# A change to a kernel

A Trainium2 kernel in Tile. Each change is traced through the code before it is run; then its result is given, and at the end why.

## The reference

~~~python
import numpy as np
import jax
import jax.numpy as jnp
def _softmax(x, axis=-1):
    return jax.nn.softmax(x, axis=axis)
def _gelu(x):
    return jax.nn.gelu(x, approximate=True)
def _silu(x):
    return jax.nn.silu(x)
def _sigmoid(x):
    return jax.nn.sigmoid(x)
def _layernorm(x, axis=-1, eps=1e-05):
    m = jnp.mean(x, axis=axis, keepdims=True)
    v = jnp.var(x, axis=axis, keepdims=True)
    return (x - m) / jnp.sqrt(v + eps)
def _scatter_add(tgt, idx, src, axis=0):
    return tgt.at[idx].add(src)
def _segment_sum(src, seg, n):
    return jax.ops.segment_sum(src, seg, n)
kernel_name = 'mk_seq_preln_d1_jaxref_r8_99ad74'
def setup_inputs(seed: int=0):
    np.random.seed(seed)
    _w = jnp.asarray
    def _L0_attn_setup():
        import jax, jax.numpy as jnp
        import numpy as np
        import math
        HIDDEN = 512
        NUM_HEADS = 32
        HEAD_DIM = HIDDEN // NUM_HEADS
        SCALE = 1.0 / HEAD_DIM
        def _alibi_slopes(n_heads: int) -> np.ndarray:
            cp2 = 2 ** math.floor(math.log2(n_heads))
            base = 2 ** (-2 ** (-(math.log2(cp2) - 3)))
            slopes = base ** np.arange(1, cp2 + 1, dtype=np.float32)
            if cp2 != n_heads:
                extra_base = 2 ** (-2 ** (-(math.log2(2 * cp2) - 3)))
                n_rem = min(cp2, n_heads - cp2)
                extra = extra_base ** np.arange(1, 1 + 2 * n_rem, 2, dtype=np.float32)
                slopes = np.concatenate([slopes, extra])
            return slopes.astype(np.float32)
        key = jax.random.key(seed)
        k1, k2, k3, k4, k5 = jax.random.split(key, 5)
        B, S = (2, 256)
        return {'hidden_states': jax.random.normal(k1, (B, S, HIDDEN), dtype=jnp.float32), 'w_attn': jax.random.normal(k2, (HIDDEN, 3 * HIDDEN), dtype=jnp.float32) * 0.02, 'b_attn': jnp.zeros((3 * HIDDEN,), dtype=jnp.float32), 'w_proj': jax.random.normal(k3, (HIDDEN, HIDDEN), dtype=jnp.float32) * 0.02, 'b_proj': jnp.zeros((HIDDEN,), dtype=jnp.float32)}
    _L0_attn_in = _L0_attn_setup()
    def _L0_ffn_setup():
        import jax, jax.numpy as jnp
        import numpy as np
        HIDDEN = 512
        INTER = 1376
        key = jax.random.key(seed)
        k0, k1, k2, k3 = jax.random.split(key, 4)
        scale_h = 1.0 / np.sqrt(HIDDEN)
        scale_i = 1.0 / np.sqrt(INTER)
        return {'x': jax.random.normal(k0, (4, 32, HIDDEN), dtype=jnp.float32), 'w_gate': jax.random.normal(k1, (INTER, HIDDEN), dtype=jnp.float32) * scale_h, 'w_up': jax.random.normal(k2, (INTER, HIDDEN), dtype=jnp.float32) * scale_h, 'w_down': jax.random.normal(k3, (HIDDEN, INTER), dtype=jnp.float32) * scale_i}
    _L0_ffn_in = _L0_ffn_setup()
    _d = {'L0_attn_hidden_states': _L0_attn_in['hidden_states'], 'L0_attn_w_attn': _L0_attn_in['w_attn'], 'L0_attn_b_attn': _L0_attn_in['b_attn'], 'L0_attn_w_proj': _L0_attn_in['w_proj'], 'L0_attn_b_proj': _L0_attn_in['b_proj'], 'L0_ffn_w_gate': _L0_ffn_in['w_gate'], 'L0_ffn_w_up': _L0_ffn_in['w_up'], 'L0_ffn_w_down': _L0_ffn_in['w_down']}
    _x0 = _d['L0_attn_hidden_states']
    _d['L0_attn_hidden_states'] = jax.random.normal(jax.random.fold_in(jax.random.key(seed), 1), (4, 512, 512), dtype=_x0.dtype)
    del _x0
    return _d
def reference(L0_attn_hidden_states, L0_attn_w_attn, L0_attn_b_attn, L0_attn_w_proj, L0_attn_b_proj, L0_ffn_w_gate, L0_ffn_w_up, L0_ffn_w_down):
    def _L0_attn_ref(hidden_states, w_attn, b_attn, w_proj, b_proj):
        import jax, jax.numpy as jnp
        import numpy as np
        import math
        HIDDEN = 512
        NUM_HEADS = 32
        HEAD_DIM = HIDDEN // NUM_HEADS
        SCALE = 1.0 / HEAD_DIM
        def _alibi_slopes(n_heads: int) -> np.ndarray:
            cp2 = 2 ** math.floor(math.log2(n_heads))
            base = 2 ** (-2 ** (-(math.log2(cp2) - 3)))
            slopes = base ** np.arange(1, cp2 + 1, dtype=np.float32)
            if cp2 != n_heads:
                extra_base = 2 ** (-2 ** (-(math.log2(2 * cp2) - 3)))
                n_rem = min(cp2, n_heads - cp2)
                extra = extra_base ** np.arange(1, 1 + 2 * n_rem, 2, dtype=np.float32)
                slopes = np.concatenate([slopes, extra])
            return slopes.astype(np.float32)
        B, S, _ = hidden_states.shape
        H, D = (NUM_HEADS, HEAD_DIM)
        qkv = hidden_states @ w_attn + b_attn
        q, k, v = jnp.split(qkv, 3, axis=-1)
        q = q.reshape(B, S, H, D)
        k = k.reshape(B, S, H, D)
        v = v.reshape(B, S, H, D)
        scores = jnp.einsum('bqhd,bkhd->bhqk', q, k) * SCALE
        slopes = jnp.asarray(_alibi_slopes(H))
        pos = jnp.arange(S)
        rel = pos[None, :] - pos[:, None]
        bias = slopes[:, None, None] * rel[None, :, :]
        causal = rel <= 0
        scores = jnp.where(causal[None, None], scores + bias[None], -jnp.inf)
        attn = jax.nn.softmax(scores, axis=-1)
        out = jnp.einsum('bhqk,bkhd->bqhd', attn, v).reshape(B, S, HIDDEN)
        return out @ w_proj + b_proj
    def _L0_ffn_ref(x, w_gate, w_up, w_down):
        import jax, jax.numpy as jnp
        import numpy as np
        HIDDEN = 512
        INTER = 1376
        gate = jax.nn.silu(jnp.einsum('bsh,ih->bsi', x, w_gate))
        up = jnp.einsum('bsh,ih->bsi', x, w_up)
        return jnp.einsum('bsi,hi->bsh', gate * up, w_down)
    x = L0_attn_hidden_states
    x = x + _L0_attn_ref(_layernorm(x, axis=-1), L0_attn_w_attn, L0_attn_b_attn, L0_attn_w_proj, L0_attn_b_proj)
    x = x + _L0_ffn_ref(_layernorm(x, axis=-1), L0_ffn_w_gate, L0_ffn_w_up, L0_ffn_w_down)
    return x
_drawn_inputs = setup_inputs
def setup_inputs(seed=0):
    import zlib
    import numpy as np
    out = dict(_drawn_inputs(seed))
    spreads = {'L0_attn_b_attn': (0.0, 0.1), 'L0_attn_b_proj': (0.0, 0.1)}
    factors = {}
    for name, (base, spread) in spreads.items():
        noise = np.random.default_rng([zlib.crc32(name.encode()), seed]).standard_normal(out[name].shape)
        drawn = base * np.exp(spread * noise) if base else spread * noise
        out[name] = jnp.asarray(drawn.astype(out[name].dtype))
    for name, factor in factors.items():
        out[name] = (out[name] * factor).astype(out[name].dtype)
    return out
~~~

## The kernel

This version passes the check below. Lines that stand in the diff are not repeated here, as marked.

~~~python
from contextlib import ExitStack
import numpy as np
import concourse.bass as bass
import concourse.tile as tile
from concourse import mybir
from concourse.masks import make_identity
from concourse._compat import with_exitstack
F32 = mybir.dt.float32
FR = mybir.dt.float32r
BF = mybir.dt.bfloat16
AF = mybir.ActivationFunctionType
ALU = mybir.AluOpType
PSUM = bass.MemoryType.PSUM
DRAM = bass.MemoryType.DRAM
B, S, HID, H, D = 4, 512, 512, 32, 16
INTER = 1376
NIT = 11
EPS = 1e-5
SCALE = 1.0 / D
NT = S // 128
# ... lines 21 to 85 stand in the diff
            act.copy(hi, raw)
# ... lines 87 to 275 stand in the diff
        sp.dma_start(lc, u3[:, 16, :].rearrange("h (a q) -> h a q", a=16))
        rc = ph1.tile([128, 32], F32, tag="rc", bufs=2, name="rc")
        dve.reciprocal(rc, lc)
        rd = dr.tile([8, S], F32, tag="rd", bufs=2, name="rd")
        sp.dma_start(rd.rearrange("h (a q) -> (h a) q", a=16), rc)
# ... lines 281 to 398 stand in the diff
    return hi.astype(np.float32), (a.astype(np.float64) - hi).astype(np.float32)
def _constants():
    slopes = (np.float64(2.0 ** (-(2.0 ** -2))) ** np.arange(1, H + 1, dtype=np.float32)).astype(np.float32)
    hi, lo = _parts(slopes)
    pos = np.arange(S, dtype=np.float32) - 256.0
    c = np.zeros((4, 2, 2, 12, 2, 2, S), np.float32)
    at = np.arange(S) // 64
    for h in range(H):
        r = c[h // 8, h % 8 // 4, h % 2, :, h % 4 // 2]
        r[0, 0], r[0, 1] = hi[h], pos
        r[1, 0], r[1, 1] = -pos, hi[h]
        r[2, 0], r[2, 1] = lo[h], pos
        r[3, 0], r[3, 1] = -pos, lo[h]
        for n in range(1, 8):
            r[3 + n, 0], r[3 + n, 1] = at == n - 1, FAR * (at >= n)
        r[11, 1] = 1.0
    mask = np.zeros((128, S), np.float32)
    mask[:, S - 128 :] = np.where(np.arange(128)[None] > np.arange(128)[:, None], -1e30, 0.0)
    return c.reshape(4, 2, 2, 12, 4 * S), mask
def kernel(**inputs):
    import concourse.bacc as bacc
    from concourse.bass_utils import run_bass_kernel_spmd
    a = {n.split("_", 2)[2] if n.startswith("L0_attn") else n[3:]: np.asarray(v) for n, v in inputs.items()}
    x = a["hidden_states"].reshape(B * S, HID)
    w = a["w_attn"]
    wqk = w[:, : 2 * HID].reshape(NK, 128, 2, 4, 4, 2, D).transpose(3, 1, 0, 2, 5, 6, 4).reshape(4, 128, NK, 256)
    bqk = a["b_attn"][: 2 * HID].reshape(2, 4, 4, 2, D).transpose(3, 4, 2, 0, 1).reshape(128, 8)
    wg, wu = a["ffn_w_gate"].T, a["ffn_w_up"].T
    gu = np.stack([wg, wu]).reshape(2, NK, 128, INTER)
    wgu = gu[..., : 10 * 128].reshape(2, NK, 128, 10, 128).transpose(3, 2, 0, 1, 4).reshape(10, 128, 2 * NK, 128)
    wgul = gu[..., 10 * 128 :].transpose(2, 0, 1, 3).reshape(128, 2 * NK, INTER - 1280)
    cst, mask = _constants()
    arrays = {
        "x": x, "wqk": wqk, "wv": w[:, 2 * HID :], "bqk": bqk, "bv": a["b_attn"][None, 2 * HID :], "wp": a["w_proj"],
        "bp": a["b_proj"][None], "wgu": wgu, "wgul": wgul, "wd": a["ffn_w_down"].T, "cst": cst, "mask": mask,
    }
    arrays = {f"in_{n}": np.ascontiguousarray(v) for n, v in arrays.items()}
# ... lines 436 to 442 stand in the diff
~~~

## The check

Each version is built for the chip and then run in the instruction-level simulator with its race detector on. The run must end, and the outputs must be finite and agree with the reference within bounds. A version can fail by a data race, a semaphore race, a deadlock, NaN or inf, wrong values, a read of memory that it has not written, or a refusal by the build. The simulator fills memory that was never written with NaN and refuses most reads of bytes that still belong to an earlier tile. Tile gives a tile its slot at its first write; tiles of one tag take their slots in the order in which the code first writes them, while other ready work may be reordered; a deadlock over slots is found when the kernel is built.

## Change 1, to the kernel above

~~~diff
--- before.py
+++ after.py
@@ -21,65 +21,69 @@
 NK = HID // 128
 KA, KB = 52, 60
 FAR = -30000.0
+PRM = dict(av0=7.0, av1=10.8, av2=12.8, boff=0.3, mx=11.2, ld=10.25, ffn=311.0, ffs=10.0, pj3=331.0, h15=323.0, nb=5.0,
+           t4=11, xb=9, P=8)
 def f(ap):
     return ap.bitcast(F32)
 @with_exitstack
 def block_kernel(ctx, tc, x, wqk, wv, bqk, bv, wp, bp, wgu, wgul, wd, cst, mask, out):
     nc = tc.nc
-    pe, act, dve, pool, sp = nc.tensor, nc.scalar, nc.vector, nc.gpsimd, nc.sync
+    act, dve, pool, sp = nc.scalar, nc.vector, nc.gpsimd, nc.sync
+    def matmul(*args, **kw):
+        tc.keep_in_program_order(nc.tensor.matmul(*args, **kw))
+    def transpose(*args):
+        tc.keep_in_program_order(nc.tensor.transpose(*args))
     cp = ctx.enter_context(tc.tile_pool(name="cst", bufs=1))
     wb = ctx.enter_context(tc.tile_pool(name="wb", bufs=1))
     com = ctx.enter_context(tc.tile_pool(name="com", bufs=1))
     dr = ctx.enter_context(tc.tile_pool(name="dr", bufs=1, space=DRAM))
     ps = ctx.enter_context(tc.tile_pool(name="ps", bufs=1, space=PSUM))
-    def bank(tag, bufs):
-        return ps.tile([128, 512], F32, tag=tag, bufs=bufs, name=tag)
-    def b_mm():
-        return bank("mm", 2)
-    def b_sb():
-        return bank("sb", 3)
-    def b_pa():
-        return bank("pa", 2)
-    def b_av():
-        return bank("av", 1)
+    def bank():
+        return ps.tile([128, 512], F32, tag="bank", bufs=8, name="bank")
     ident = cp.tile([128, 128], F32, name="ident")
     make_identity(nc, ident)
     nhalf = cp.tile([128, NT], F32, name="nhalf")
     pool.memset(nhalf, -0.5)
-    def layer_norm(src, b, xnT):
-        xs = []
-        mv = com.tile([128, NT, 2], F32, tag="mv", bufs=2, name="mv")
-        for t in range(NT):
-            xt = com.tile([128, HID], F32, tag="x", bufs=4, name="xt")
+    def norm_steps(src, b, xs):
+        box = {}
+        def stats(t):
+            if t == 0:
+                box["mv"] = com.tile([128, NT, 2], F32, tag="mv", bufs=2, name="mv")
+            xt = com.tile([128, HID], F32, tag="x", bufs=PRM["xb"], name="xt")
             sp.dma_start(xt, src[b * S + t * 128 : b * S + (t + 1) * 128, :])
             st = com.tile([128, 6], F32, tag="bst", bufs=2, name="st")
             dve.bn_stats(st, xt)
-            dve.bn_aggr(mv[:, t, :], st)
+            dve.bn_aggr(box["mv"][:, t, :], st)
             xs.append(xt)
-        ve = com.tile([128, NT], F32, tag="ve", bufs=2, name="ve")
-        pool.tensor_scalar(ve, mv[:, :, 1], EPS, None, ALU.add)
-        r0 = com.tile([128, NT], F32, tag="r0", bufs=2, name="r0")
-        pool.tensor_tensor(r0, ve, nhalf, ALU.pow)
-        r1 = com.tile([128, NT], F32, tag="r1", bufs=2, name="r1")
-        dve.tensor_tensor(r1, r0, r0, ALU.mult)
-        dve.tensor_tensor(r1, r1, ve, ALU.mult)
-        dve.tensor_scalar(r1, r1, -0.5, 1.5, ALU.mult, ALU.add)
-        dve.tensor_tensor(r1, r1, r0, ALU.mult)
-        for t in range(NT):
-            dve.tensor_scalar(xs[t], xs[t], mv[:, t, 0:1], r1[:, t : t + 1], ALU.subtract, ALU.mult)
-        for k in range(NK):
-            p = b_mm()
+        def scale():
+            ve = com.tile([128, NT], F32, tag="ve", bufs=2, name="ve")
+            pool.tensor_scalar(ve, box["mv"][:, :, 1], EPS, None, ALU.add)
+            r0 = com.tile([128, NT], F32, tag="r0", bufs=2, name="r0")
+            pool.tensor_tensor(r0, ve, nhalf, ALU.pow)
+            r1 = com.tile([128, NT], F32, tag="r1", bufs=2, name="r1")
+            dve.tensor_tensor(r1, r0, r0, ALU.mult)
+            dve.tensor_tensor(r1, r1, ve, ALU.mult)
+            dve.tensor_scalar(r1, r1, -0.5, 1.5, ALU.mult, ALU.add)
+            dve.tensor_tensor(r1, r1, r0, ALU.mult)
+            box["r1"] = r1
+        def apply(t):
+            mv = box["mv"]
+            dve.tensor_scalar(xs[t], xs[t], mv[:, t, 0:1], box["r1"][:, t : t + 1], ALU.subtract, ALU.mult)
+        return [(stats, t) for t in range(NT)] + [(scale,)] + [(apply, t) for t in range(NT)]
+    def transposed(xs, xnT, ks=range(NK)):
+        for k in ks:
+            p = bank()
             for t in range(NT):
-                pe.transpose(p[:, t * 128 : (t + 1) * 128], xs[t][:, k * 128 : (k + 1) * 128], ident)
+                transpose(p[:, t * 128 : (t + 1) * 128], xs[t][:, k * 128 : (k + 1) * 128], ident)
             act.copy(xnT[k][:, 0, :], p)
             dve.tensor_tensor(xnT[k][:, 1, :], p, f(xnT[k][:, 0, :]), ALU.subtract)
     def xnT_tiles(pl):
-        return [pl.tile([128, 2, S], FR, tag="xnT", bufs=4, name="xnT") for _ in range(NK)]
+        return [pl.tile([128, 2, S], FR, tag="t4", bufs=PRM["t4"], name="xnT") for _ in range(NK)]
     def mm3(p, pairs):
         n = 0
         for (wh, wl), (xh, xl) in pairs:
             for a, c in ((wh, xh), (wh, xl), (wl, xh)):
-                pe.matmul(p, a, c, start=(n == 0), stop=(n == 3 * len(pairs) - 1))
+                matmul(p, a, c, start=(n == 0), stop=(n == 3 * len(pairs) - 1))
                 n += 1
     def split(hi, lo, raw, eng="dve"):
         if eng == "act":
@@ -87,189 +91,225 @@
         else:
             dve.tensor_copy(hi, raw)
         dve.tensor_tensor(lo, raw, f(hi), ALU.subtract)
-    def raw_tile(shape, src):
-        r = com.tile([128, 1024], F32, tag="raw", bufs=1, name="raw")
-        n = int(np.prod(shape[1:]))
-        v = r[: shape[0], :n]
-        if len(shape) == 3:
-            v = v.rearrange("p (a c) -> p a c", a=shape[1])
-        elif len(shape) == 4:
-            v = v.rearrange("p (a b c) -> p a b c", a=shape[1], b=shape[2])
+    def raw_tile(src):
+        p, n = src.shape[0], int(np.prod(src.shape[1:]))
+        r = com.tile([128, 512], F32, tag="x", bufs=PRM["xb"], name="raw")
+        v = r[:p, :n]
+        if len(src.shape) == 3:
+            v = v.rearrange("p (a c) -> p a c", a=src.shape[1])
         sp.dma_start(v, src)
         return v
     def load_wqk(hg):
         w = wb.tile([128, 2, NK, 256], FR, tag=f"w{hg}", name="wqk_t")
-        r = raw_tile([128, NK, 256], wqk[hg])
-        hq, hk = w[:, 0, :, 0:128], w[:, 0, :, 128:256]
-        dve.tensor_scalar(hq, r[:, :, 0:128], SCALE, None, ALU.mult)
-        dve.scalar_tensor_tensor(w[:, 1, :, 0:128], r[:, :, 0:128], SCALE, f(hq), ALU.mult, ALU.subtract)
-        act.copy(hk, r[:, :, 128:256])
-        dve.tensor_tensor(w[:, 1, :, 128:256], r[:, :, 128:256], f(hk), ALU.subtract)
+        for n in range(2):
+            k = slice(2 * n, 2 * n + 2)
+            r = raw_tile(wqk[hg, :, k, :])
+            hq, hk = w[:, 0, k, 0:128], w[:, 0, k, 128:256]
+            dve.tensor_scalar(hq, r[:, :, 0:128], SCALE, None, ALU.mult)
+            dve.scalar_tensor_tensor(w[:, 1, k, 0:128], r[:, :, 0:128], SCALE, f(hq), ALU.mult, ALU.subtract)
+            act.copy(hk, r[:, :, 128:256])
+            dve.tensor_tensor(w[:, 1, k, 128:256], r[:, :, 128:256], f(hk), ALU.subtract)
         return w
     def load_rows(src, k2, tag):
         w = wb.tile([128, 2, 2, 512], FR, tag=tag, name="wrow_t")
-        r = raw_tile([128, 2, 512], src[k2 * 256 : k2 * 256 + 256, :].rearrange("(k p) c -> p k c", p=128))
-        split(w[:, 0], w[:, 1], r, "act")
+        for n in range(2):
+            r0 = k2 * 256 + n * 128
+            split(w[:, 0, n], w[:, 1, n], raw_tile(src[r0 : r0 + 128, :]), "act")
         return w
     W = [None] * 4
-    xnT = xnT_tiles(com)
-    layer_norm(x, 0, xnT)
+    Wv = [None, None]
+    Wp = [None, None]
+    xnTs = {0: xnT_tiles(com)}
+    xs0 = []
+    for fn, *args in norm_steps(x, 0, xs0):
+        fn(*args)
+    W[0] = load_wqk(0)
     bq_t = cp.tile([128, 8], F32, name="bq_t")
     sp.dma_start(bq_t, bqk)
     dve.tensor_scalar(bq_t[:, 0:4], bq_t[:, 0:4], SCALE, None, ALU.mult)
-    W[0] = load_wqk(0)
     cd = dr.tile([4, 2, 2, 12, 4 * S], FR, name="cd")
     for hg in range(4):
         pool.dma_start(cd[hg], cst[hg])
-    W[1] = load_wqk(1)
-    mask_t = cp.tile([128, S], F32, name="mask_t")
-    sp.dma_start(mask_t, mask)
-    bp_t = cp.tile([128, HID], F32, name="bp_t")
-    sp.dma_start(bp_t, bp[0:1, :].broadcast_to((128, HID)))
     x1d = dr.tile([B * S, HID], F32, name="x1d")
     p1 = ExitStack()
     ph1 = p1.enter_context(tc.tile_pool(name="ph1", bufs=1))
+    mask_t = cp.tile([128, S], F32, name="mask_t")
     bv_t = ph1.tile([128, HID], F32, name="bv_t")
-    sp.dma_start(bv_t, bv[0:1, :].broadcast_to((128, HID)))
-    Wv = [None, None]
-    Wp = [None, None]
-    def qk_proj(hg, xnT):
-        cs = []
-        for qk in range(2):
-            c = com.tile([128, 2, S], FR, tag="hl", bufs=3, name="c")
-            p = b_mm()
-            m = slice(qk * 128, qk * 128 + 128)
-            mm3(p, [((W[hg][:, 0, k, m], W[hg][:, 1, k, m]), (xnT[k][:, 0, :], xnT[k][:, 1, :])) for k in range(NK)])
+    bp_t = cp.tile([128, HID], F32, name="bp_t")
+    events = []
+    def at(t, fn, *args):
+        events.append((t, len(events), fn, args))
+    def spread(t0, t1, steps):
+        for n, (fn, *args) in enumerate(steps):
+            at(t0 + (n + 0.5) * (t1 - t0) / len(steps), fn, *args)
+    def mm3_steps(get_p, pairs, done):
+        todo = [(a, c) for (w, x2) in pairs for a, c in ((w(0), x2(0)), (w(0), x2(1)), (w(1), x2(0)))]
+        box = {}
+        def one(n):
+            if n == 0:
+                box["p"] = get_p()
+            a, c = todo[n]
+            matmul(box["p"], a(), c(), start=(n == 0), stop=(n == len(todo) - 1))
+            if n == len(todo) - 1:
+                done(box["p"])
+        return [(one, n) for n in range(len(todo))]
+    qds = {}
+    stacks = {}
+    vals = {}
+    aTs = {}
+    uds = {}
+    def qk_steps(u, qk):
+        b, hg = divmod(u, 4)
+        m = slice(qk * 128, qk * 128 + 128)
+        def w(k):
+            return lambda h: (lambda: W[hg][:, h, k, m])
+        def xx(k):
+            return lambda h: (lambda: xnTs[b][k][:, h, :])
+        def done(p):
+            c = com.tile([128, 2, S], FR, tag="t4", bufs=PRM["t4"], name="c")
             bias = bq_t[:, qk * 4 + hg : qk * 4 + hg + 1]
             act.activation(c[:, 0, :], p, AF.Identity, bias=bias)
             dve.scalar_tensor_tensor(c[:, 1, :], p, bias, f(c[:, 0, :]), ALU.add, ALU.subtract)
-            cs.append(c)
-        return cs
-    def stacks_of(hg, cs):
-        qd = dr.tile([3, 128, 2, S], F32, tag="qd", bufs=3, name="qd")
-        rows = qd.rearrange("n p q c -> p n q c")
-        for qk, his, lo in ((0, slice(0, 2), 2), (1, slice(0, 3, 2), 1)):
-            sp.dma_start(rows[:, his, qk, :], f(cs[qk])[:, 0:1, :].broadcast_to((128, 2, S)))
-            sp.dma_start(rows[:, lo, qk, :], f(cs[qk])[:, 1, :])
-        src = qd.rearrange("n (a d s l) q c -> n a s d (l q c)", a=2, d=D, s=2)
-        sts = []
-        for s in range(2):
-            st = ph1.tile([128, 2, 2, S], FR, tag="st", bufs=4, name="st")
-            sf = f(st).rearrange("p l q c -> p (l q c)")
-            for a in range(2):
-                for n in range(3):
-                    sp.dma_start(sf[64 * a + 16 * n : 64 * a + 16 * n + 16, :], src[n, a, s])
-                sp.dma_start(sf[64 * a + 48 : 64 * a + 60, :], f(cd[hg, s, a]))
-            sts.append(st)
-        return sts
-    def v_proj(xnT):
-        vs = []
-        for t in range(NT):
+            if qk == 0:
+                qds[u] = dr.tile([3, 128, 2, S], F32, tag="qd", bufs=3, name="qd")
+            rows = qds[u].rearrange("n p q c -> p n q c")
+            his, lo = ((slice(0, 2), 2), (slice(0, 3, 2), 1))[qk]
+            sp.dma_start(rows[:, his, qk, :], f(c)[:, 0:1, :].broadcast_to((128, 2, S)))
+            sp.dma_start(rows[:, lo, qk, :], f(c)[:, 1, :])
+        return mm3_steps(bank, [(w(k), xx(k)) for k in range(NK)], done)
+    def v_steps(b, t):
+        c = slice(t * 128, t * 128 + 128)
+        def w(k):
+            return lambda h: (lambda: xnTs[b][k][:, h, c])
+        def xx(k):
+            return lambda h: (lambda: Wv[k // 2][:, h, k % 2, :])
+        def done(p):
             v = ph1.tile([128, 33, 17], F32, tag="v", bufs=6, name="v")
             pool.memset(v[:, :, 16:17], 1.0)
             pool.memset(v[:, 32, 0:16], 0.0)
-            p = b_mm()
-            c = slice(t * 128, t * 128 + 128)
-            mm3(p, [((xnT[k][:, 0, c], xnT[k][:, 1, c]), (Wv[k // 2][:, 0, k % 2, :], Wv[k // 2][:, 1, k % 2, :])) for k in range(NK)])
             dve.tensor_tensor(
                 v[:, 0:32, 0:16],
                 p.rearrange("p (h d) -> p h d", d=16),
                 bv_t.rearrange("p (h d) -> p h d", d=16),
                 ALU.add,
             )
-            vs.append(v.rearrange("p h d -> p (h d)"))
-        return vs
-    def pass_a(st):
-        M = ph1.tile([128, 16], F32, tag="M", bufs=2, name="M")
-        junk = ph1.tile([128, S], BF, tag="junk", bufs=1, name="junk")
+            vals[b, t] = v.rearrange("p h d -> p (h d)")
+        return mm3_steps(bank, [(w(k), xx(k)) for k in range(NK)], done)
+    def proj_steps(b, t):
+        c = slice(t * 128, t * 128 + 128)
+        def w(k):
+            return lambda h: (lambda: aTs[4 * b + k][:, h, c])
+        def xx(k):
+            return lambda h: (lambda: Wp[k // 2][:, h, k % 2, :])
+        def done(p):
+            r0 = b * S + t * 128
+            xr = com.tile([128, HID], F32, tag="x", bufs=PRM["xb"], name="xr")
+            sp.dma_start(xr, x[r0 : r0 + 128, :])
+            pool.tensor_tensor(xr, xr, bp_t, ALU.add)
+            dve.tensor_tensor(xr, p, xr, ALU.add)
+            sp.dma_start(x1d[r0 : r0 + 128, :], xr)
+        return mm3_steps(bank, [(w(k), xx(k)) for k in range(4)], done)
+    def load_stack(su):
+        u, s = divmod(su, 2)
+        src = qds[u].rearrange("n (a d s l) q c -> n a s d (l q c)", a=2, d=D, s=2)
+        st = ph1.tile([128, 2, 2, S], FR, tag="st", bufs=4, name="st")
+        sf = f(st).rearrange("p l q c -> p (l q c)")
+        for a in range(2):
+            for n in range(3):
+                sp.dma_start(sf[64 * a + 16 * n : 64 * a + 16 * n + 16, :], src[n, a, s])
+            sp.dma_start(sf[64 * a + 48 : 64 * a + 60, :], f(cd[u % 4, s, a]))
+        stacks[su] = st
+    def pass_a(su, t0):
+        box = {}
         def scores(p, c0, c, i):
             l, r0 = c // 2, 64 * (c % 2)
-            n = 128 * (i + 1)
-            pe.matmul(
+            st, n = stacks[su], 128 * (i + 1)
+            matmul(
                 p[:, c0 : c0 + n], st[r0 : r0 + KA, l, 0, 128 * i : 128 * i + 128], st[r0 : r0 + KA, l, 1, 0:n],
                 start=True, stop=True,
             )
         def top(p, c0, c, i):
             n = 128 * (i + 1)
             dve.tensor_tensor_reduce(
-                junk[:, :n], p[:, c0 : c0 + n], mask_t[:, S - n :], 1.0, -3.0e38, ALU.add, ALU.max,
-                M[:, 4 * c + i : 4 * c + i + 1],
+                box["junk"][:, :n], p[:, c0 : c0 + n], mask_t[:, S - n :], 1.0, -3.0e38, ALU.add, ALU.max,
+                box["M"][:, 4 * c + i : 4 * c + i + 1],
             )
+        def fill(parts):
+            if not box:
+                box["M"] = ph1.tile([128, 16], F32, tag="M", bufs=2, name="M")
+                box["junk"] = ph1.tile([128, S], BF, tag="junk", bufs=1, name="junk")
+            p = bank()
+            for part in parts:
+                scores(p, *part)
+            for part in parts:
+                top(p, *part)
+        fills = []
         for c in range(4):
-            p = b_pa()
-            scores(p, 0, c, 3)
-            top(p, 0, c, 3)
-            p = b_pa()
-            scores(p, 0, c, 2)
-            scores(p, 384, c, 0)
-            top(p, 0, c, 2)
-            top(p, 384, c, 0)
-        for a in range(2):
-            p = b_pa()
-            for c in (a, a + 2):
-                scores(p, 128 * (c - a), c, 1)
-            for c in (a, a + 2):
-                top(p, 128 * (c - a), c, 1)
-        p = b_pa()
-        pe.transpose(p[0:16, 0:128], M, ident)
-        mt = ph1.tile([16, 128], FR, tag="mt", bufs=2, name="mt")
-        act.activation(mt, p[0:16, 0:128], AF.Copy, scale=-1.0)
-        for l in range(2):
-            sp.dma_start(
-                f(st)[KB - 1 : 128 : 64, l, 0, :].rearrange("a (i q) -> a i q", i=4),
-                f(mt)[8 * l : 8 * l + 8, :],
-            )
-    def pass_b(st, vs, hg, s, ud):
+            fills += [[(0, c, 3)], [(0, c, 2), (384, c, 0)]]
+        fills += [[(0, a, 1), (256, a + 2, 1)] for a in range(2)]
+        for n, parts in enumerate(fills):
+            at(t0 + n, fill, parts)
+        def maxima():
+            p = bank()
+            transpose(p[0:16, 0:128], box["M"], ident)
+            mt = ph1.tile([16, 128], FR, tag="mt", bufs=2, name="mt")
+            act.activation(mt, p[0:16, 0:128], AF.Copy, scale=-1.0)
+            for l in range(2):
+                sp.dma_start(
+                    f(stacks[su])[KB - 1 : 128 : 64, l, 0, :].rearrange("a (i q) -> a i q", i=4),
+                    f(mt)[8 * l : 8 * l + 8, :],
+                )
+        at(t0 + PRM["mx"], maxima)
+    def pass_b(su, t0):
+        u, s = divmod(su, 2)
+        b, hg = divmod(u, 4)
+        box = {}
+        P = {}
         def scores(p, c0, c, j):
             l, r0 = c // 2, 64 * (c % 2)
-            n = S - 128 * j
-            pe.matmul(
+            st, n = stacks[su], S - 128 * j
+            matmul(
                 p[:, c0 : c0 + n], st[r0 : r0 + KB, l, 1, 128 * j : 128 * j + 128], st[r0 : r0 + KB, l, 0, 128 * j : S],
                 start=True, stop=True,
             )
-        def expd(p, step, blocks):
-            P = ph1.tile([128, S], F32, tag="P", bufs=8, name="P")
-            act.activation(P, p, AF.Exp)
-            d = P.rearrange("p (a q) -> p a q", q=128)[:, 0 : 1 + step * (blocks - 1) : step, :]
+        def fill(parts, step):
+            p = bank()
+            for part in parts:
+                scores(p, *part)
+            pt = ph1.tile([128, S], F32, tag="P", bufs=PRM["P"], name="P")
+            act.activation(pt, p, AF.Exp)
+            d = pt.rearrange("p (a q) -> p a q", q=128)[:, 0 : 1 + step : max(step, 1), :]
             pool.affine_select(
-                d, d, pattern=[[0, blocks], [1, 128]], compare_op=ALU.is_ge, fill=0.0, base=0, channel_multiplier=-1
+                d, d, pattern=[[0, len(parts)], [1, 128]], compare_op=ALU.is_ge, fill=0.0, base=0, channel_multiplier=-1
             )
-            return P
-        U = b_av()
-        def av(Ps, c0s, j):
-            n = S - 128 * j
+            for c0, c, j in parts:
+                P[c, j] = pt[:, c0 : c0 + S - 128 * j]
+        def av(j):
+            if j == 0:
+                box["U"] = bank()
             for c in range(4):
                 h = hg * 8 + s * 4 + c
-                pe.matmul(
-                    U[32 * c : 32 * c + 32, 128 * j : S], vs[j][:, 17 * h : 17 * h + 32], Ps[c][:, c0s[c] : c0s[c] + n],
+                matmul(
+                    box["U"][32 * c : 32 * c + 32, 128 * j : S], vals[b, j][:, 17 * h : 17 * h + 32], P[c, j],
                     start=(j == 0), stop=(j == 2),
                 )
-        X = []
-        for c in range(4):
-            p = b_sb()
-            scores(p, 0, c, 0)
-            X.append(expd(p, 1, 1))
-        av(X, (0,) * 4, 0)
-        Y = []
-        for c in range(4):
-            p = b_sb()
-            scores(p, 0, c, 1)
-            scores(p, 384, c, 3)
-            Y.append(expd(p, 3, 2))
-        av(Y, (0,) * 4, 1)
-        av(Y, (384,) * 4, 3)
-        Z = []
-        for a in range(2):
-            p = b_sb()
-            scores(p, 0, a, 2)
-            scores(p, 256, a + 2, 2)
-            Z.append(expd(p, 2, 2))
-        av(Z + Z, (0, 0, 256, 256), 2)
-        ue = ph1.tile([128, S], F32, tag="ue", bufs=2, name="ue")
-        act.copy(ue, U)
-        sp.dma_start(ud[128 * s : 128 * s + 128, :], ue)
-    def attn_heads(ud):
-        u3 = ud.rearrange("(h r) q -> h r q", r=32)
+            if j == 2:
+                ue = ph1.tile([128, S], F32, tag="ue", bufs=2, name="ue")
+                act.copy(ue, box["U"])
+                if s == 0:
+                    uds[u] = dr.tile([256, S], F32, tag="ud", bufs=4, name="ud")
+                sp.dma_start(uds[u][128 * s : 128 * s + 128, :], ue)
+        fills = [([(0, c, 0)], 0) for c in range(4)]
+        fills += [([(0, c, 1), (384, c, 3)], 3) for c in range(4)]
+        fills += [([(0, a, 2), (256, a + 2, 2)], 2) for a in range(2)]
+        for n, args in enumerate(fills):
+            at(t0 + n, fill, *args)
+        at(t0 + PRM["av0"], av, 0)
+        at(t0 + PRM["av1"], av, 1)
+        at(t0 + PRM["av1"], av, 3)
+        at(t0 + PRM["av2"], av, 2)
+    def attn_heads(u):
+        u3 = uds[u].rearrange("(h r) q -> h r q", r=32)
         uc = ph1.tile([128, S], F32, tag="uc", bufs=2, name="uc")
         sp.dma_start(uc, u3[:, 0:16, :])
         lc = ph1.tile([128, 32], F32, tag="lc", bufs=2, name="lc")
@@ -281,118 +321,168 @@
         rb = ph1.tile([128, S], F32, tag="rb", bufs=1, name="rb")
         sp.dma_start(rb, rd.rearrange("h (o q) -> h o q", o=1).broadcast_to((8, 16, S)))
         pool.tensor_tensor(uc, uc, rb, ALU.mult)
-        aT = ph1.tile([128, 2, S], FR, tag="aT", bufs=4, name="aT")
+        aT = com.tile([128, 2, S], FR, tag="t4", bufs=PRM["t4"], name="aT")
         act.copy(aT[:, 0, :], uc)
         dve.tensor_tensor(aT[:, 1, :], uc, f(aT[:, 0, :]), ALU.subtract)
-        return aT
-    def out_proj(b, aTs):
-        for t in range(NT):
-            r0 = b * S + t * 128
-            xr = com.tile([128, HID], F32, tag="o", bufs=3, name="xr")
-            sp.dma_start(xr, x[r0 : r0 + 128, :])
-            pool.tensor_tensor(xr, xr, bp_t, ALU.add)
-            p = b_mm()
-            c = slice(t * 128, t * 128 + 128)
-            mm3(p, [((aTs[k][:, 0, c], aTs[k][:, 1, c]), (Wp[k // 2][:, 0, k % 2, :], Wp[k // 2][:, 1, k % 2, :])) for k in range(4)])
-            dve.tensor_tensor(xr, p, xr, ALU.add)
-            sp.dma_start(x1d[r0 : r0 + 128, :], xr)
-    units = [(b, hg) for b in range(B) for hg in range(4)]
-    stacks, vals, aTs = {}, {}, {}
-    xnTs = {0: xnT}
-    def prep(u):
-        b, hg = units[u]
-        stacks[u] = stacks_of(hg, qk_proj(hg, xnTs[b]))
-    prep(0)
-    W[2], W[3] = load_wqk(2), load_wqk(3)
-    for s in range(2):
-        pass_a(stacks[0][s])
-    for n in range(2):
-        Wv[n] = load_rows(wv, n, f"w{4 + n}")
-    vals[0] = v_proj(xnTs[0])
-    prep(1)
-    for n in range(2):
-        Wp[n] = load_rows(wp, n, f"w{6 + n}")
-    for u, (b, hg) in enumerate(units):
-        ud = dr.tile([256, S], F32, tag="ud", bufs=2, name="ud")
-        for s in range(2):
-            pass_b(stacks[u][s], vals[b], hg, s, ud)
-            if u + 1 < len(units):
-                pass_a(stacks[u + 1][s])
-            if s == 0 and u >= 1:
-                aTs[u - 1] = attn_heads(uds)
-            if s == 0 and hg == 1 and b >= 1:
-                out_proj(b - 1, [aTs[4 * (b - 1) + k] for k in range(4)])
-        uds = ud
-        if u + 2 < len(units):
-            if hg == 2:
-                xnTs[b + 1] = xnT_tiles(com)
-                layer_norm(x, b + 1, xnTs[b + 1])
-            prep(u + 2)
-            if hg == 3:
-                vals[b + 1] = v_proj(xnTs[b + 1])
-    aTs[15] = attn_heads(uds)
-    out_proj(3, [aTs[12 + k] for k in range(4)])
-    p1.close()
-    ph2 = ctx.enter_context(tc.tile_pool(name="ph2", bufs=1))
-    GU, DN = [], []
+        aTs[u] = aT
+    NS = 2 * 4 * B
+    def gemms(t0, t1, *items):
+        spread(10.0 * t0, 10.0 * t1, [s for item in items for s in item])
+    def weights_1():
+        W[1] = load_wqk(1)
+        sp.dma_start(bv_t, bv[0:1, :].broadcast_to((128, HID)))
+        sp.dma_start(mask_t, mask)
+        for n in range(2):
+            Wv[n] = load_rows(wv, n, f"w{4 + n}")
+        W[2] = load_wqk(2)
+    def weights_2():
+        W[3] = load_wqk(3)
+        sp.dma_start(bp_t, bp[0:1, :].broadcast_to((128, HID)))
+        for n in range(2):
+            Wp[n] = load_rows(wp, n, f"w{6 + n}")
+    def xT_first():
+        transposed(xs0, xnTs[0])
+    def xT_next(b, t0):
+        xs = []
+        spread(t0 - 12.0, t0 - 2.0, norm_steps(x, b, xs))
+        def tp(k):
+            if k == 0:
+                xnTs[b] = xnT_tiles(com)
+            transposed(xs, xnTs[b], [k])
+        spread(t0, t0 + PRM["nb"], [(tp, k) for k in range(NK)])
+    at(-60.0, xT_first)
+    at(-50.0, weights_1)
+    gemms(-5, -4, qk_steps(0, 0), qk_steps(0, 1))
+    at(-40.0, load_stack, 0)
+    at(-40.0, load_stack, 1)
+    gemms(-4, -3, qk_steps(1, 0), qk_steps(1, 1))
+    at(-30.0, load_stack, 2)
+    at(-30.0, load_stack, 3)
+    gemms(-3, -2, v_steps(0, 0), v_steps(0, 1))
+    pass_a(0, -30.0)
+    gemms(-2, -1, v_steps(0, 2), v_steps(0, 3))
+    pass_a(1, -20.0)
+    gemms(-1, 0, qk_steps(2, 0), qk_steps(2, 1))
+    at(0.0, weights_2)
+    for su in range(NS):
+        t0 = 10.0 * su
+        pass_b(su, t0 + PRM["boff"])
+        if su + 2 < NS:
+            pass_a(su + 2, t0)
+        if su + 4 < NS:
+            at(t0 + PRM["ld"], load_stack, su + 4)
+    for b in range(B):
+        t = 8 * b
+        if b:
+            gemms(t, t + 0.8, v_steps(b, 2), v_steps(b, 3))
+        gemms(t + 0.8, t + 2, qk_steps(4 * b + 3, 0), qk_steps(4 * b + 3, 1))
+        if b + 1 < B:
+            xT_next(b + 1, 10.0 * t + 20.0)
+            u = 4 * b + 4
+            gemms(
+                t + 2.5, t + 8, qk_steps(u, 0), qk_steps(u, 1), qk_steps(u + 1, 0), qk_steps(u + 1, 1),
+                qk_steps(u + 2, 0), qk_steps(u + 2, 1), v_steps(b + 1, 0), v_steps(b + 1, 1),
+            )
+    for b in range(B - 1):
+        p0 = 8 * B - 6 + 2 * b
+        gemms(p0, p0 + 2, *[proj_steps(b, t) for t in range(NT)])
+        for k in range(4):
+            at(10.0 * p0 - 15.0 + 2.0 * k, attn_heads, 4 * b + k)
+    for k in range(3):
+        at(10.0 * NS - 8.0 + 2.0 * k, attn_heads, 12 + k)
+    at(PRM["h15"], attn_heads, 15)
+    gemms(PRM["pj3"] / 10, PRM["pj3"] / 10 + 4, *[proj_steps(3, t) for t in range(NT)])
+    GU, DN = {}, {}
+    late = {}
     def wslot(n):
+        n = n if n < 6 else (n + 2 if n < 15 else n - 9)
         if n < 8:
             return wb.tile([128, 2, 1024], FR, tag=f"w{n}", name="wf")
-        return ph2.tile([128, 2, 1024], FR, tag=f"f{n}", name="wf")
-    slot = 0
-    for it in range(NIT):
+        return late["pool"].tile([128, 2, 1024], FR, tag=f"f{n}", name="wf")
+    def load_gu(it, slot):
         m = min(128, INTER - it * 128)
         w = wslot(slot)
-        slot += 1
         n = 2 * NK * m
-        r = raw_tile([128, 2 * NK, m], wgu[it] if m == 128 else wgul)
-        rf = r.rearrange("p a c -> p (a c)")
-        split(w[:, 0, :n], w[:, 1, :n], rf, "act")
-        GU.append(w[:, :, :n].rearrange("p h (g k m) -> p h g k m", g=2, k=NK))
+        src = wgu[it] if m == 128 else wgul
+        for g in range(2):
+            r = raw_tile(src[:, g * NK : g * NK + NK, :]).rearrange("p a c -> p (a c)")
+            c = slice(g * NK * m, (g + 1) * NK * m)
+            split(w[:, 0, c], w[:, 1, c], r, "act")
+        GU[it] = w[:, :, :n].rearrange("p h (g k m) -> p h g k m", g=2, k=NK)
+    def load_dn(it, slot):
+        w = wslot(slot).rearrange("p h (i c) -> p h i c", i=2)
+        for i in range(2):
+            if it + i < NIT:
+                m = min(128, INTER - (it + i) * 128)
+                r = raw_tile(wd[(it + i) * 128 : (it + i) * 128 + m, :])
+                split(w[:m, 0, i, :], w[:m, 1, i, :], r, "act")
+                DN[it + i] = w[:, :, i, :]
+    def open_late():
+        p1.close()
+        late["pool"] = ctx.enter_context(tc.tile_pool(name="ph2", bufs=1))
+    loads = []
+    for it in range(NIT):
+        loads.append((load_gu, it, len(loads)))
         if it % 2 == 0:
-            wdn = wslot(slot).rearrange("p h (i c) -> p h i c", i=2)
-            slot += 1
-        r = raw_tile([m, HID], wd[it * 128 : it * 128 + m, :])
-        split(wdn[:m, 0, it % 2, :], wdn[:m, 1, it % 2, :], r, "act")
-        DN.append(wdn[:, :, it % 2, :])
-    for b in range(B):
-        xT = xnT_tiles(com if b % 2 == 0 else ph2)
-        layer_norm(x1d, b, xT)
-        accs = None
-        def down(it, hl, accs):
+            loads.append((load_dn, it, len(loads)))
+    spread(262.0, 320.0, loads[:6])
+    t_late = PRM["h15"] + 0.1
+    at(t_late, open_late)
+    spread(t_late + 0.1, t_late + 0.2, loads[6:15])
+    at(PRM["pj3"] + 40.1, loads[15][0], *loads[15][1:])
+    at(PRM["pj3"] + 40.1, loads[16][0], *loads[16][1:])
+    def ffn(b, times):
+        box = {}
+        xs = []
+        t0 = times[0]
+        spread(t0 - 40.0, t0 - 10.0, norm_steps(x1d, b, xs))
+        def tp(k):
+            if k == 0:
+                box["xT"] = xnT_tiles(com)
+            transposed(xs, box["xT"], [k])
+        spread(t0 - 10.0, t0, [(tp, k) for k in range(NK)])
+        def up_gate(it):
             m = min(128, INTER - it * 128)
+            xT = box["xT"]
+            p = []
+            for g in range(2):
+                p.append(bank())
+                mm3(p[g][:m], [((GU[it][:, 0, g, k], GU[it][:, 1, g, k]), (xT[k][:, 0, :], xT[k][:, 1, :])) for k in range(NK)])
+            sg = com.tile([128, S], F32, tag="x", bufs=PRM["xb"], name="sg")
+            act.activation(sg[:m], p[0][:m], AF.Silu)
+            dve.tensor_tensor(sg[:m], sg[:m], p[1][:m], ALU.mult)
+            hl = com.tile([128, 2, S], FR, tag="t4", bufs=PRM["t4"], name="hl")
+            act.copy(hl[:m, 0, :], sg[:m])
+            dve.tensor_tensor(hl[:m, 1, :], sg[:m], f(hl[:m, 0, :]), ALU.subtract)
+            box[it] = hl
+        def down(it):
+            m = min(128, INTER - it * 128)
+            if it == 0:
+                box["accs"] = [bank() for _ in range(NT)]
             for t in range(NT):
                 c = slice(t * 128, t * 128 + 128)
                 for n, (a, w) in enumerate(((0, 0), (1, 0), (0, 1))):
-                    pe.matmul(
-                        accs[t], hl[:m, a, c], DN[it][:m, w, :],
+                    matmul(
+                        box["accs"][t], box[it][:m, a, c], DN[it][:m, w, :],
                         start=(it == 0 and n == 0), stop=(it == NIT - 1 and n == 2),
                     )
-        prev = None
+        def finish():
+            for t in range(NT):
+                r0 = b * S + t * 128
+                xr = com.tile([128, HID], F32, tag="x", bufs=PRM["xb"], name="xr")
+                sp.dma_start(xr, x1d[r0 : r0 + 128, :])
+                dve.tensor_tensor(xr, box["accs"][t], xr, ALU.add)
+                sp.dma_start(out[r0 : r0 + 128, :], xr)
         for it in range(NIT):
-            m = min(128, INTER - it * 128)
-            pg = b_mm()
-            mm3(pg[:m], [((GU[it][:, 0, 0, k], GU[it][:, 1, 0, k]), (xT[k][:, 0, :], xT[k][:, 1, :])) for k in range(NK)])
-            pu = b_pa()
-            mm3(pu[:m], [((GU[it][:, 0, 1, k], GU[it][:, 1, 1, k]), (xT[k][:, 0, :], xT[k][:, 1, :])) for k in range(NK)])
-            sg = ph2.tile([128, S], F32, tag="sg", bufs=2, name="sg")
-            act.activation(sg[:m], pg[:m], AF.Silu)
-            dve.tensor_tensor(sg[:m], sg[:m], pu[:m], ALU.mult)
-            hl = com.tile([128, 2, S], FR, tag="hl", bufs=3, name="hl")
-            act.copy(hl[:m, 0, :], sg[:m])
-            dve.tensor_tensor(hl[:m, 1, :], sg[:m], f(hl[:m, 0, :]), ALU.subtract)
-            if prev is not None:
-                if accs is None:
-                    accs = [b_sb(), b_sb(), b_sb(), b_av()]
-                down(it - 1, prev, accs)
-            prev = hl
-        down(NIT - 1, prev, accs)
-        for t in range(NT):
-            r0 = b * S + t * 128
-            xr = com.tile([128, HID], F32, tag="o", bufs=3, name="xr")
-            sp.dma_start(xr, x1d[r0 : r0 + 128, :])
-            dve.tensor_tensor(xr, accs[t], xr, ALU.add)
-            sp.dma_start(out[r0 : r0 + 128, :], xr)
+            at(times[it], up_gate, it)
+            at(times[it] + 15.0, down, it)
+        at(times[-1] + 15.1, finish)
+    for b in range(B):
+        ffn(b, [PRM["ffn"] + PRM["ffs"] * (b * NIT + it) for it in range(NIT)])
+    for _, _, fn, args in sorted(events, key=lambda e: e[:2]):
+        fn(*args)
+    if "pool" not in late:
+        p1.close()
 def _parts(a):
     m, e = np.frexp(a.astype(np.float64))
     hi = np.ldexp(np.rint(m * 4096.0), e - 12)
@@ -436,7 +526,7 @@
     nc = bacc.Bacc("TRN2", target_bir_lowering=False, num_devices=1)
     args = [nc.dram_tensor(n, v.shape, F32, kind="ExternalInput").ap() for n, v in arrays.items()]
     args.append(nc.dram_tensor("out_x", (B * S, HID), F32, kind="ExternalOutput").ap())
-    with tile.TileContext(nc) as tc:
+    with tile.TileContext(nc, schedule_with_timeline_sim=True) as tc:
         block_kernel(tc, *args)
     r = run_bass_kernel_spmd(nc, [arrays], core_ids=[0])
     return np.asarray(r.results[0]["out_x"]).reshape(B, S, HID)
~~~

### Trace

1. Hunks in order.
- Hunk 1: adds `PRM`. PE calls are wrapped in `tc.keep_in_program_order`. The four PSUM tags merge into `bank`, bufs=8. Layer norm is split into steps. Tag `x` goes to bufs=9, and `xnT` moves to tag `t4`, bufs=11.
- Hunk 2: `raw` and `xr` join tag `x`; `c` joins `t4`. All work after the opening loads and the first layer norm becomes timed events through `at`/`spread`. `ud` goes from bufs=2 to 4 and is created inside `av(2)`.
- Hunk 3: `aT` joins `t4`. The timetable is set: `attn_heads` at 245 and later, FFN from 311, `open_late` closes `ph1`. The `wslot` map is new. Events are sorted by (time, index).
- Hunk 4: `schedule_with_timeline_sim=True`.

2. SBUF, bytes per partition, small tiles rounded to 32.
- `cp`: 512+32+32+2048+2048 = 4672.
- `wb`: 8×8192 = 65536.
- `com`: 9×2048 + 11×4096 + 320 = 63808.
- `ph1`: bv 2048, v 6×2272, st 32768, M 128, junk 1024, mt 1024, P 16384, ue 4096, uc 4096, lc and rc 512, rb 2048, total 77760.
- Sum 211776, against about 208 KiB = 212992, the usable size in the Trainium skill, "SBUF — State Buffer". It fits by about 1,200 bytes.
- `ph2` holds f8..f16 = 73728, smaller than the `ph1` it replaces. PSUM is 8 tiles of 2 KiB, 8 banks.

3. Are the dictionary names set before use?
- `qk_steps(0,·)` ends at −40.2 and `load_stack(0)` runs at −40.
- `load_stack(4)` at 10.25 needs unit 2, done by 0. `load_stack(8)` at 50.25 needs unit 4, done at 25+24×0.573 ≈ 38.7.
- From su=2 on, `pass_a(su+2, t0)` uses a stack loaded at t0−9.75.
- `av(3)` of su=8 at 91.1 needs `vals[1,3]`, done at 88.
- `W[3]` is set at 0 and first used at 8. `GU[4]` is set near 323.2 and used at 351. `GU[10]` is set at 371.1 and used at 411.
No lookup runs ahead of its assignment.

4. Slots of `st` and `v`. `load_stack(su+4)` at t0+10.25 follows the last score fill of stack su at t0+9.3, so four slots suffice. The seventh `v` tile, `vals[1,2]` near 84, follows the last read of `vals[0,0]` at 77.3. Both take their slots in written order.

5. `x1d` and weight reuse. `proj_steps(0,t)` stores at 264.8, 269.8, 274.8 and 279.8. The FFN `stats(t)` loads at 272.7, 276, 279.3 and 282.7, each after its store. Slots w0..w5 are refilled from 266.8, after the last `W[3]` read at 260 and the last `Wv` read at 248. Slots w6 and w7 are refilled at 371.1, after `proj_steps(3)` ends before 371.

6. PSUM groups in `pass_a` and `pass_b`. Offsets 0, 384 and 256 match the widths 384+128 and 256+256, and heads a and a+2 share `r0`, hence one row tile. In `av` the order is j = 0, 1, 3, 2, with `start=(j == 0)` per 32-partition quadrant covering all 512 columns. For `step=0` the slice is `0:1:1` with one part, so it covers one block. The values are consistent.

7. Tag `ud`. `uds[u] = dr.tile([256, S], F32, tag="ud", bufs=4, name="ud")` is first written by `sp.dma_start(uds[u][128 * s : ...], ue)` at 20u+13.1: ud0 at 13.1, ud4 at 93.1, ud6 at 133.1, ud15 at 313.1. Its only readers are the `uc` and `lc` loads in `attn_heads(u)`. Those events sit at `10.0 * p0 - 15.0 + 2.0 * k` with p0 = 26 for b=0, that is 245, 247, 249 and 251. By 245, twelve tiles ud0..ud11 have been written against four slots. Can reordering of ready work free the slots early?

8. Following the reordering.
- `uc` has bufs=2. The `uc` and `lc` loads for u=0 and u=1 can be pulled forward, which frees ud0 and ud1 for ud4 and ud5.
- ud6 needs ud2 or ud3 released, which needs a third `uc` slot.
- uc0 is released only after `act.copy(aT[:, 0, :], uc)` and the `dve.tensor_tensor` behind it. uc1 needs the second `aT`, which comes later still.
- `aT` is now `com.tile(..., tag="t4")`, so its first write follows every `t4` tile that the code writes before 245.
- The last of these is `c` of `qk_steps(14,1)`: the sixth item of the 185..240 spread, with its `bank()` first written near 219.7 and done near 226.
So ud6 gets no slot until the bank of 219.7 has been filled.

9. Can PE reach 219.7 while ud6 waits?
- The `ue` tiles of su=12 and su=13 both drain into ud6, so both slots of `ue` (bufs=2) stay held.
- `act.copy(ue, box["U"])` for su=14 has no slot, so that `U` bank is never released. The same holds for each later su.
- `box["U"] = bank()` occurs at 10su+7.3: 147.3, 157.3, up to 217.3 for su=21. That makes eight held banks out of bufs=8.
- `bank` tiles are first written in code order, so the bank of 219.7 comes after U21 and finds no slot.
The cycle is: ud6 → uc2 → uc0 → aT0 → c(14,1) → bank → U14 → ue → ud6. Every link is a slot or a data dependency, so no schedule breaks it.

10. The tail. `av(2)` of su=31 is at 310.3+12.8 and `open_late` is at 323.0+0.1. In units of 2^-44 both fractions round to 1759218604442, a tie. The `av` event has the lower index, so its `ue` is allocated before `p1.close()`, and no closed pool is used. However, `at(PRM["h15"], attn_heads, 15)` is at 323.0, before that `av(2)`. Its loads read rows 128..255 of ud15 ahead of the only DMA that writes them. That is a read of unwritten or earlier-tile bytes, met late in a simulator run.

11. Operands and unseen code. `sg` and `xr` are read with one PSUM input each on DVE, and `pool.tensor_tensor(xr, xr, bp_t, ...)` touches SBUF only. The largest `raw_tile` view is 512 columns and `wgul` gives 384. The definitions of `keep_in_program_order` and of the timeline option are not printed, and the Trainium skill does not say what they accept. The cycle of step 9 does not rest on them.

12. Weighing. The slot cycle through `ud`, `uc`, `t4`, `bank` and `ue` holds on every schedule, and a deadlock over slots is found when the kernel is built. It therefore comes before the early read of ud15 in step 10, which needs a run. Space is tight but inside the limit by the byte count. The forecast is a deadlock reported at build, with the ud15 read as the next fault in line.

Verdict before the run: it deadlocks (chance of passing: 3 in 100).

### Result

The version produced NaN or inf.

~~~text
NonfiniteError: ud_6096 has 32768 nan elements, 50%
~~~

## Trying a fix

Step 10 found it. The `uc` view of `ud_6096` is 8×16×512 = 65536 elements; the 32768 NaN are heads 4 to 7, rows 128..255. `h15=323.0` must exceed 310+0.3+12.8 = 323.1, with `open_late` still later; raising `h15` moves both.

~~~diff
--- before.py
+++ after.py
@@ -22,5 +22,5 @@
 KA, KB = 52, 60
 FAR = -30000.0
-PRM = dict(av0=7.0, av1=10.8, av2=12.8, boff=0.3, mx=11.2, ld=10.25, ffn=311.0, ffs=10.0, pj3=331.0, h15=323.0, nb=5.0,
+PRM = dict(av0=7.0, av1=10.8, av2=12.8, boff=0.3, mx=11.2, ld=10.25, ffn=311.0, ffs=10.0, pj3=331.0, h15=323.2, nb=5.0,
            t4=11, xb=9, P=8)
 def f(ap):
~~~

The `ud` store at 323.1 now precedes `attn_heads` 15 at 323.2 and `open_late` at 323.3; late weights still load before 351 and `aTs[15]` before 331. No tile or byte is added. The slot cycle forecast over `ud` in steps 8 and 9 remains the main doubt, but the failing version, with the same four slots, got past the build to a value error, which weighs against it. Chance of passing: 77 in 100.

The patched version passed the check.

The run confirms that the patch cures the fault and that no second failure follows in the simulator; a chip was not tried. The order gained is only what the data needs, and no part of the change is given up. `h15` stays a literal, 0.1 above `av(2)` of su=31, so raising `boff` or `av2` by more than that reopens the fault. The run also settles the doubt about the `ud` slots: no deadlock arises.

## Why change 1 failed

The rule comes from the code and the check: events are traced in sorted order, and a read traced before its writer does not wait for it. The tile already existed from su=30 at 313.1, so the lookup in `uds` succeeded and hid the missing half. In the earlier kernel `aTs[15] = attn_heads(uds)` stood after the whole loop, which protected it.

A chip would be harmed too (not run): heads 28..31 of batch 3 would be built from stale HBM bytes.

The trace in hindsight. Step 10 found the real fault, but step 12 ranked it second. Step 10 called the read one of "unwritten or earlier-tile bytes", without applying the NaN fill that turns it into the reported error.

Step 8 most likely went wrong at "ud6 needs ud2 or ud3 released". It assumed that `bufs=4` makes a tile of the DRAM pool `dr` wait for a slot as SBUF tiles do. Step 9 then called the cycle unbreakable, and step 12 repeated that it holds on every schedule; both claims are false. The times of steps 8 and 9 recount correctly (219.7, 217.3, eight banks), so this link is the likely false one.

The failing version built and ran, and the patched version passed with the same `ud` lines and the same reads from 245, so the deadlock is not real. How the builder treats slots of a DRAM tag is not printed, so that link was uncertain, while 323.0 against 323.1 was certain from the code and should have led step 12.

To carry over. When work is re-emitted from a sorted timetable, compare each reader's time with the last writer of every part of its tile, above all at the final unit. Rank such a certain early read above a slot cycle that depends on how a DRAM tag's `bufs` is handled.
